# A change to a kernel

A Trainium2 kernel in raw Bass. Each change is traced through the code before it is run; then its result is given, and at the end why.

## The inputs

The reference program's inputs, by name, type and shape:

~~~text
x: float32 [16, 128, 128, 128]
L0_conv_Wf: float32 [128, 128]
L0_conv_bf: float32 [128]
L0_conv_Wi: float32 [128, 128]
L0_conv_bi: float32 [128]
L0_conv_Wd: float32 [128, 128]
L0_conv_bd: float32 [128]
L0_conv_A_real: float32 [64, 7, 7]
L0_conv_A_imag: float32 [64, 7, 7]
L0_conv_B_real: float32 [64, 7, 7]
L0_conv_B_imag: float32 [64, 7, 7]
L1_conv_A_kernel: float32 [128, 7, 7]
L1_conv_B_kernel: float32 [128, 7, 7]
L1_conv_gate_A_kernel: float32 [128, 7, 7]
L1_conv_gate_B_kernel: float32 [128, 7, 7]
L1_conv_W_out: float32 [128, 128]
L1_conv_b_out: float32 [128]
~~~

## The kernel

This version passes the check below. Parts that the changes do not touch are left out, as marked.

~~~python
from contextlib import ExitStack
import numpy as np
import concourse.bass as bass
from concourse import mybir
F32 = mybir.dt.float32
F32R = mybir.dt.float32r
BF16 = mybir.dt.bfloat16
ALU = mybir.AluOpType
ACT = mybir.ActivationFunctionType
AX = mybir.AxisListType
P = 128
B, H, W, C = 16, 128, 128, 128
CH = C // 2
TAPS = 7
G = 32
CG = C // G
WB = 32
NWB = W // WB
TILES = NWB * B
SW = 8
SUBS = WB // SW
HALF = SW * CH
FULL = SW * C
GN_EPS = 1e-5
TINY = 2.0 ** -63
def view(ap, *dims):
    return bass.AP(ap.tensor, ap.offset, [list(ap.ap[0])] + [list(d) for d in dims])
def stats_of_x(nc, x, rstd_c, nmr_c, ones_n, mask):
    NPX = B * G
    with ExitStack() as ctx:
# ... lines 31 to 33 left out
        m2 = ctx.enter_context(nc.sbuf_tensor("xm2", [P, NPX], F32))
        mean = ctx.enter_context(nc.sbuf_tensor("xmean", [P, NPX], F32))
        sd = ctx.enter_context(nc.sbuf_tensor("xsd", [P, NPX], F32))
# ... lines 37 to 44 left out
        steps = ctx.enter_context(nc.semaphore("xsteps"))
        block = ctx.enter_context(nc.Block())
        @block.sync
        def _(sp):
            for u in range(2):
                sp.dma_start(img[u][:, :], x[u].rearrange("h w c -> h (w c)")).then_inc(img_in[u], 16)
            with sp.Fori(0, B // 2 - 1) as i:
                for u in range(2):
                    sp.wait_ge(counted, (i * 2 + (u + 1)) * G)
                    src = x[bass.ds(i * 2 + (2 + u), 1)].rearrange("a h w c -> (a h) (w c)")
                    sp.dma_start(img[u][:, :], src).then_inc(img_in[u], 16)
        @block.vector
        def _(v):
            with v.Fori(0, B // 2) as i:
                for u in range(2):
                    v.wait_ge(img_in[u], (i + 1) * 16)
                    for g in range(G):
                        v.bn_stats(st[:, bass.ds(i * 2 + u, 1), g, :],
                                   view(img[u][:, g * CG:g * CG + 1], [C, W], [1, CG])).then_inc(counted, 1)
            n = [0]
            def step(ins):
                ins.then_inc(steps, 1)
                n[0] += 1
                v.wait_ge(steps, n[0])
# ... lines 69 to 71 left out
            step(v.tensor_tensor(dev[:, 1, :], fl[:, :, 4], mps[:, :], ALU.subtract))
            step(v.tensor_copy(mean[:, :], mps[:, :]))
            step(v.tensor_tensor(m2[:, :], fl[:, :, 2], fl[:, :, 5], ALU.add))
            step(v.tensor_tensor(dev[:, :, :], dev[:, :, :], dev[:, :, :], ALU.mult))
            step(v.tensor_tensor(dev[:, 0, :], dev[:, 0, :], dev[:, 1, :], ALU.add))
            step(v.scalar_tensor_tensor(dev[:, 0, :], m2[:, :], 1.0 / (W * CG // 2), dev[:, 0, :],
                                        ALU.mult, ALU.add))
            v.wait_ge(var_ready, 1)
            step(v.tensor_scalar(m2[:, :], vps[:, :], GN_EPS, None, ALU.add))
            v.wait_ge(sd_ready, 1)
            step(v.reciprocal(rs[:, :], sd[:, :]))
            step(v.scalar_tensor_tensor(mean[:, :], mean[:, :], -1.0, rs[:, :], ALU.mult, ALU.mult))
            for src, dst in ((rs, rstd_c), (mean, nmr_c)):
                step(v.tensor_tensor(dev[:, 0, :].rearrange("p (b g) -> p b g", g=G),
                                     src[:, :].rearrange("p (b g) -> p b g", g=G),
                                     view(mask[:, 0:1], [0, B], [1, G]), ALU.mult))
                step(v.reduce_sum(dst[:, :], dev[:, 0, :].rearrange("p (b g) -> p b g", g=G), axis=AX.X))
        @block.tensor
        def _(pe):
            fl = st[:, :, :, :].rearrange("p b g s -> p (b g) s")
            pe.wait_ge(counted, B * G)
            pe.matmul(mps[:, :], ones_n[:, :], fl[:, :, 1], start=True, stop=False)
            pe.matmul(mps[:, :], ones_n[:, :], fl[:, :, 4], start=False, stop=True).then_inc(mean_ready, 1)
            pe.wait_ge(steps, 7)
            pe.matmul(vps[:, :], ones_n[:, :], dev[:, 0, :], start=True, stop=True).then_inc(var_ready, 1)
        @block.scalar
        def _(act):
            act.wait_ge(steps, 8)
            act.activation(sd[:, :], m2[:, :], ACT.Sqrt).then_inc(sd_ready, 1)
def setup(nc, d, s, rows_dram):
    with ExitStack() as ctx:
# ... lines 103 to 105 left out
        kmraw = ctx.enter_context(nc.sbuf_tensor("km_raw", [2 * TAPS * TAPS, 4 * CH], F32))
        kmsign = ctx.enter_context(nc.sbuf_tensor("km_sign", [2 * TAPS * TAPS, 4 * CH], F32))
# ... lines 108 to 110 left out
        steps = ctx.enter_context(nc.semaphore("setup_steps"))
# ... lines 112 to 115 left out
        def _(sp):
            n = 0
            for dst, src in ((taps[:, :, :], d["taps"]), (raw[:, 0, :], d["bf"]), (raw[:, 1, :], d["bi"]),
                             (raw[:, 2, :], d["bd"]), (raw[:, 3, :], d["b_out"]),
                             (kmraw[:, :], d["km"]), (kmsign[:, :], d["km_sign"]),
                             (s["wfi"][:, 0:C], d["Wf"]), (s["wfi"][:, C:2 * C], d["Wi"]), (s["wd"][:, :], d["Wd"]),
                             (s["wout"][:, :], d["W_out"]), (s["ident"][:, :], d["ident"]),
                             (s["mask"][:, :], d["mask"]), (s["apad"][:, :, :], d["apad"])):
# ... lines 124 to 130 stand in the diff
                for r in range(4):
                    sp.dma_start(s["b_d"][k:k + 1, r, :], parts[:, k, 2, :]).then_inc(placed, 16)
                    sp.dma_start(s["b_o"][k:k + 1, r, :], parts[:, k, 3, :]).then_inc(placed, 16)
            sp.dma_start(rows_dram, rows[:, :, :].rearrange("c q n -> c (q n)")).then_inc(rows_out, 16)
            sp.wait_ge(placed, 3 * 10 * 16)
            sp.wait_ge(rows_out, 16)
        @block.vector
        def _(v):
            n = [0]
            def step(ins):
                ins.then_inc(steps, 1)
                n[0] += 1
                v.wait_ge(steps, n[0])
            step(v.memset(s["ones_n"][:, :], 1.0 / (2 * P)))
# ... lines 145 to 149 left out
            step(v.tensor_copy(rows[:, :, 0:3], taps[:, :, 4:7]))
            step(v.tensor_copy(rows[:, :, 252:255], taps[:, :, 0:3]))
            step(v.tensor_scalar(raw[:, 0, :], raw[:, 0, :], 2.0, None, ALU.add))
            step(v.tensor_copy(parts[:, 0, :, :], raw[:, :, :]))
            step(v.tensor_tensor(rest[:, :, :], raw[:, :, :], parts[:, 0, :, :], ALU.subtract))
            step(v.tensor_copy(parts[:, 1, :, :], rest[:, :, :]))
# ... lines 156 to 168 stand in the diff
            return ctx.enter_context(nc.sbuf_tensor(name, shape, dt))
# ... lines 170 to 264 stand in the diff
                        pe.matmul(pZ[:, bank, :], s["ones3"][0:3, :], s["b_fi"][0:3, :, :], start=True, stop=False)
                        for w in (2 * bank, 2 * bank + 1):
                            last = pe.matmul(pZ[:, bank, (w % 2) * 256:(w % 2) * 256 + 256], xnT[par][:, w, :],
                                             s["wfi"][:, :], start=False, stop=w % 2 == 1)
                    last.then_inc(pe_z, 1)
                pe.wait_ge(v_done, vn(sblk, "sp", back=1))
                for bank in range(2):
                    pe.matmul(pD[:, bank, :], s["ones3"][0:3, :], s["b_d"][0:3, :, :], start=True, stop=False)
                    for w in range(4):
                        last = pe.matmul(pD[:, bank, w * C:(w + 1) * C], xnT[par][:, 4 * bank + w, :],
                                         s["wd"][:, :], start=False, stop=w == 3)
                last.then_inc(pe_z, 1)
                for j in range(2):
# ... lines 278 to 287 stand in the diff
                sg = tmp[:, 4:8, :].rearrange("p a n -> p (a n)")
# ... lines 289 to 381 stand in the diff
                step("rx", lambda: tsc(rx, er, -1.0, negx, ALU.add, ALU.mult))
                step("sy", lambda: tts(ep, ss, y, ALU.mult))
                step("snx", lambda: tts(g1, ss, negx, ALU.mult))
                step("syd", lambda: tts(t2, ep, d, ALU.mult))
                step("syt", lambda: tts(t2t2, ep, t, ALU.mult))
# ... lines 387 to 435 stand in the diff
        prep = not (last and cc == CG - 1)
        if not last and cc == 3:
            dve += ["mean", "de", "do", "m2", "dq", "ds", "vs", "ve", "rs"]
            act += ["sq"]
        if prep:
# ... lines 441 to 446 left out
        act += [f"{n}{cc}" for n in ("s1_", "c1_", "sb", "ln")]
    return dve, act
def layer1_conv(nc, x1, hs, rows_dram, s):
    XW = W + 10
    with ExitStack() as ctx:
        def sb(name, shape, dt=F32):
            return ctx.enter_context(nc.sbuf_tensor(name, shape, dt))
        def sem(name):
            return ctx.enter_context(nc.semaphore(name))
        NQ = 3 * TAPS
        xg = sb("xg", [P, B, NWB, CG, WB])
# ... lines 458 to 460 left out
        xn = [sb(f"xn{i}", [P, B, XW]) for i in range(2)]
        xhi = [sb(f"xhi{i}", [P, B, XW], F32R) for i in range(2)]
        xlo = [sb(f"xlo{i}", [P, B, XW], F32R) for i in range(2)]
        og = sb("og", [P, B, NWB, CG, WB])
# ... lines 465 to 477 left out
        pe_zg, pe_zb, pe_ga, pe_mean, pe_var = (sem(n) for n in ("pe_zg", "pe_zb", "pe_ga", "pe_mean", "pe_var"))
        v_done, a_done = sem("cv_done"), sem("ca_done")
        xg_in, t_in = sem("xg_in"), [sem(f"t_in{i}") for i in range(2)]
        hs_out = sem("hs_out")
        first_v, first_a, first_p = sem("first_v"), sem("first_a"), sem("first_p")
        block = ctx.enter_context(nc.Block())
        names = {last: channel_steps(last) for last in (False, True)}
        place = {last: [{n: i + 1 for i, n in enumerate(x)} for x in names[last]] for last in (False, True)}
        KV1, KA1 = (len(x) for x in names[False])
        def vc(g, name, last=False, back=0):
            return g * KV1 + ((1 - back) * KV1 + place[last][0][name])
        def ac(g, name, last=False, back=0):
# ... lines 490 to 499 left out
        def _(sp):
            sp.sem_inc(hs_out, 16)
            def load_group(g):
                src = x1[g] if isinstance(g, int) else x1[bass.ds(g, 1)].rearrange("a h b e c w -> (a h) b e c w")
                sp.dma_start(xg[:, :, :, :, :].rearrange("p b e c w -> p (b e c w)"),
                             src.rearrange("h b e c w -> h (b e c w)")).then_inc(xg_in, 16)
            def load_taps(c, par):
                base = rows_dram[bass.ds(c, 1), :]
                src = bass.AP(base.tensor, base.offset, [[1, P], [256, NQ], [1, P]])
                sp.dma_start(traw[par][:, :, :], src).then_inc(t_in[par], 16)
# ... lines 510 to 512 left out
            def do(g, last):
                for cc in range(CG):
                    if cc == 2 and not last:
                        sp.wait_ge(v_done, vc(g, "hr2"))
# ... lines 517 to 520 left out
                sp.wait_ge(v_done, vc(g, "ob3", last))
                dst = (hs[g] if isinstance(g, int) else hs[bass.ds(g, 1)].rearrange("a h b e c w -> (a h) b e c w"))
# ... lines 523 to 525 left out
            sp.wait_ge(hs_out, 16 * (G + 1))
        @block.tensor
        def _(pe):
            pe.sem_inc(pe_zg, 8)
            pe.sem_inc(pe_zb, 8)
            pe.sem_inc(pe_ga, 2)
            pe.sem_inc(pe_mean, 1)
            pe.sem_inc(pe_var, 1)
# ... lines 534 to 554 left out
            def do(g, last):
                for cc in range(CG):
                    par = cc % 2
                    if cc == 0:
                        pe.wait_ge(v_done, vc(g, "tl3", back=1))
                        pe.wait_ge(a_done, ac(g, "ga3", back=1))
                    else:
                        pe.wait_ge(v_done, vc(g, f"tl{cc - 1}", last))
                        pe.wait_ge(a_done, ac(g, f"ga{cc - 1}", last))
                    conv(pG, 0, par, range(3))
                    if cc == 3 and not last:
                        pe.wait_ge(v_done, vc(g, "bt3_2"))
                        mean_mm().then_inc(pe_mean, 1)
                    conv(pG, 0, par, range(3, 5))
                    if cc == 3 and not last:
                        pe.wait_ge(v_done, vc(g, "vs"))
# ... lines 571 to 573 left out
                    if cc == 3 and not last:
                        pe.wait_ge(v_done, vc(g, "ve"))
                    pe.wait_ge(v_done, vc(g, "bt3_3", back=1) if cc == 0 else vc(g, f"bt3_{cc - 1}", last))
                    conv(pB, TAPS, par, range(3))
                    pe.wait_ge(a_done, ac(g, f"z0_{cc}", last))
# ... lines 579 to 586 left out
        def _(act):
            def split(par, tick):
                tick("xh", lambda: act.activation(xhi[par][:, :, :].rearrange("p b w -> p (b w)"),
                                                  xn[par][:, :, :].rearrange("p b w -> p (b w)"), ACT.Copy))
                tick("th", lambda: act.activation(thi[par][:, :, :].rearrange("p q m -> p (q m)"),
                                                  traw[par][:, 0:2 * TAPS, :].rearrange("p q m -> p (q m)"), ACT.Copy))
# ... lines 593 to 596 left out
            split(0, lambda name, f: f().then_inc(first_a, 1))
            act.sem_inc(a_done, KA1)
            def do(g, last):
                for cc in range(CG):
                    nxt = (cc + 1) % 2
                    def step(name, f):
                        f().then_inc(a_done, 1)
                    if cc == 3 and not last:
                        act.wait_ge(v_done, vc(g, "ve"))
                        step("sq", lambda: act.activation(sq[:, :], ve[:, :], ACT.Sqrt))
                    if not (last and cc == CG - 1):
                        act.wait_ge(v_done, vc(g, f"hr{cc}", last))
# ... lines 609 to 611 left out
                    for k in range(4):
                        act.wait_ge(pe_zg, chan(g, cc) * 4 + (k + 1))
                        if k == 0:
                            act.wait_ge(v_done, vc(g, "bt3_3", back=1) if cc == 0 else vc(g, f"bt3_{cc - 1}", last))
# ... lines 616 to 618 left out
                    act.wait_ge(v_done, vc(g, f"at{cc}", last))
                    step("s1", lambda: act.activation(s1[:, :, :], at[:, :, :], ACT.Sigmoid))
                    step("c1", lambda: act.activation(c1[:, :, :], at[:, :, :], ACT.Sigmoid, scale=-1.0))
                    act.wait_ge(v_done, vc(g, f"bt3_{cc}", last))
                    step("sb", lambda: act.activation(lns[:, :], bt[:, :], ACT.Sigmoid, scale=-1.0))
                    act.wait_ge(a_done, ac(g, f"sb{cc}", last))
# ... lines 625 to 627 left out
        def _(v):
            tts, tsc = v.tensor_tensor, v.scalar_tensor_tensor
# ... lines 630 to 643 left out
            def norm(cc, par, step):
                src = view(xg[:, 0, 0, cc, 0:1], [NWB * CG * WB, B], [CG * WB, NWB], [1, WB])
# ... lines 646 to 655 left out
            def first(name, f):
# ... lines 657 to 673 left out
            v.sem_inc(v_done, KV1)
            def do(g, last):
                done = [0]
                order = names[last][0]
                def step(name, f, follows=True):
                    assert order[done[0]] == name, (order[done[0]], name)
                    v.wait_ge(v_done, g * KV1 + (KV1 + done[0] - (0 if follows else 1)))
                    f().then_inc(v_done, 1)
                    done[0] += 1
                for cc in range(CG):
                    par, nxt = cc % 2, (cc + 1) % 2
                    if cc == 3 and not last:
# ... lines 686 to 690 left out
                        v.wait_ge(a_done, ac(g, "sq"))
                        step("rs", rs_)
                    if not (last and cc == CG - 1):
                        v.wait_ge(pe_ga, chan(g, cc))
                        norm((cc + 1) % CG, nxt, lambda name, f: step(f"{name}{cc}", f))
                        v.wait_ge(a_done, ac(g, f"th{cc}", last))
# ... lines 697 to 702 left out
                    v.wait_ge(a_done, ac(g, f"ga{cc}", last))
                    step(f"at{cc}", lambda: tts(at[:, :, :], sga[:, :, :], apad_of(c), ALU.mult))
                    v.wait_ge(a_done, ac(g, f"c1_{cc}", last))
# ... lines 706 to 714 left out
                    v.wait_ge(a_done, ac(g, f"ln{cc}", last))
# ... lines 716 to 727 left out
def layer1_out(nc, x1, hs, y, s):
    with ExitStack() as ctx:
        def sb(name, shape, dt=F32):
            return ctx.enter_context(nc.sbuf_tensor(name, shape, dt))
        def sem(name):
            return ctx.enter_context(nc.semaphore(name))
        ht = [sb(f"ht{i}", [P, C, WB]) for i in range(2)]
        xt = [sb(f"x1t{i}", [P, C, WB]) for i in range(2)]
        yt = [sb(f"yt{i}", [P, WB, C]) for i in range(2)]
        hT = [sb(f"hT{i}", [P, 4, P]) for i in range(2)]
        pT = [ctx.enter_context(nc.psum_tensor(f"dT{i}", [P, 512], F32)) for i in range(2)]
        pO = [ctx.enter_context(nc.psum_tensor(f"dO{i}", [P, 512], F32)) for i in range(2)]
        NQD = WB // 4
        h_in, x_in, y_out = ([sem(f"{n}{i}") for i in range(2)] for n in ("h_in", "x1_in", "y_out"))
        pe_T, pe_O, a_done, v_done = sem("pe_T"), sem("pe_O"), sem("da_done"), sem("dv_done")
# ... lines 743 to 750 left out
        def _(sp):
            for u in range(2):
                sp.sem_inc(y_out[u], 16)
            with sp.Fori(0, NWB) as wb:
# ... lines 755 to 759 left out
                def store(b, u):
                    sp.wait_ge(v_done, (wb * B + b) * NQD + (2 + NQD))
                    sp.dma_start(y[bass.ds(b, 1), :, bass.ds(wb * WB, WB), :].rearrange("a h w c -> (a h) (w c)"),
                                 yt[u][:, :, :].rearrange("p w c -> p (w c)")).then_inc(y_out[u], 16)
                for u in range(2):
                    load(u, u)
                with sp.Fori(0, B // 2 - 1) as ip:
                    for u in range(2):
                        store(ip * 2 + u, u)
                        load(ip * 2 + (2 + u), u)
                for u in range(2):
                    store(B - 2 + u, u)
            for u in range(2):
                sp.wait_ge(y_out[u], 16 * (TILES // 2 + 1))
        @block.tensor
        def _(pe):
            pe.sem_inc(pe_O, 2)
            def body(pair, n, u, k):
                r = k % 2
                if k == 0:
                    pe.wait_ge(h_in[u], (pair + 1) * 16)
                pe.wait_ge(a_done, n + 1)
                for w in range(4):
                    last = pe.transpose(pT[r][:, w * P:(w + 1) * P], ht[u][:, :, 4 * k + w], s["ident"][:, :])
                last.then_inc(pe_T, 1)
                pe.wait_ge(v_done, n + 1)
                pe.matmul(pO[r][:, :], s["ones3"][0:3, :], s["b_o"][0:3, :, :], start=True, stop=False)
                pe.wait_ge(a_done, n + 3)
                for w in range(4):
                    last = pe.matmul(pO[r][:, w * C:(w + 1) * C], hT[r][:, w, :], s["wout"][:, :], start=False, stop=w == 3)
                last.then_inc(pe_O, 1)
            tiles(pe, body)
        @block.scalar
        def _(act):
            act.sem_inc(a_done, 2)
            def body(pair, n, u, k):
                r = k % 2
                act.wait_ge(pe_T, n + 1)
                act.wait_ge(pe_O, n + 1)
                act.activation(view(hT[r][:, 0, P - 1:P], [P, 4], [-1, P]),
                               pT[r][:, :].rearrange("p (w h) -> p w h", h=P), ACT.Copy).then_inc(a_done, 1)
            tiles(act, body)
        @block.vector
        def _(v):
            v.sem_inc(v_done, 2)
            def body(pair, n, u, k):
                r = k % 2
                if k == 0:
                    v.wait_ge(x_in[u], (pair + 1) * 16)
                    v.wait_ge(y_out[u], (pair + 1) * 16)
                v.wait_ge(pe_O, n + 3)
                v.tensor_tensor(yt[u][:, 4 * k:4 * k + 4, :], view(xt[u][:, 0, 4 * k:4 * k + 1], [1, 4], [WB, C]),
                                pO[r][:, :].rearrange("p (w c) -> p w c", c=C), ALU.add).then_inc(v_done, 1)
            tiles(v, body)
PHASES = 4
def build(nc, d, y):
    with ExitStack() as ctx:
# ... lines 817 to 823 stand in the diff
            "b_d": sb("b_d", [3, 4, C], BF16), "b_o": sb("b_o", [3, 4, C], BF16),
            "apad": sb("apad", [P, C, 8]), "rstd": sb("rstd", [C, B]), "nmr": sb("nmr", [C, B]),
        }
        rows_dram = nc.dram_tensor("rows_dram", (C, 3 * TAPS * 256), F32).ap()
        x1 = nc.dram_tensor("x1", (G, H, B, NWB, CG, WB), F32).ap()
        hs = nc.dram_tensor("hs", (G, H, B, NWB, CG, WB), F32).ap()
        setup(nc, d, s, rows_dram)
        stats_of_x(nc, d["x"], s["rstd"], s["nmr"], s["ones_n"], s["mask"])
# ... lines 832 to 834 left out
def constants():
# ... lines 836 to 841 left out
    sign = np.ones((2 * TAPS * TAPS, 4 * CH), np.float32)
    sign[TAPS * TAPS:, CH:2 * CH] = -1
    sign[TAPS * TAPS:, 3 * CH:] = -1
    mask = (np.arange(C)[:, None] // CG == np.arange(G)[None]).astype(np.float32)
    return {"basis": basis, "km_sign": sign, "ident": np.eye(P, dtype=np.float32), "mask": mask}
# ... lines 847 to 869 left out
~~~

## The check

Each version is built for the chip and then run in the instruction-level simulator with its race detector on. The run must end, and the outputs must be finite and agree with the reference within bounds. A version can fail by a data race, a semaphore race, a deadlock, NaN or inf, wrong values, a read of memory that it has not written, or a refusal by the build. The simulator fills memory that was never written with NaN and refuses most reads of bytes that still belong to an earlier tile.

## Change 1, to the kernel above

~~~diff
--- before.py
+++ after.py
@@ -124,7 +124,7 @@
                 sp.dma_start(dst, src).then_inc(loaded, 16)
                 n += 16
             assert n == 14 * 16
-            sp.wait_ge(steps, 14)
+            sp.wait_ge(steps, 16)
             for k in range(3):
                 for r in range(2):
                     sp.dma_start(s["b_fi"][k:k + 1, r, :], parts[:, k, 0:2, :].rearrange("p a c -> p (a c)")).then_inc(placed, 16)
@@ -156,13 +156,16 @@
             step(v.tensor_tensor(raw[:, :, :], rest[:, :, :], parts[:, 1, :, :], ALU.subtract))
             step(v.tensor_copy(parts[:, 2, :, :], raw[:, :, :]))
             step(v.tensor_tensor(s["km"][:, :], kmraw[:, :], kmsign[:, :], ALU.mult))
-V_STEPS = ("m1 m2 fs p t d sp bxr bxi t2 g b1 v a1 t4 b2 s0 ep q0 s q er g1 y negx nry rx sy snx syd syt u "
-           "alpha beta w av n1 n2 ax mr mi fm out").split()
+            step(v.tensor_scalar(s["nident"][:, :], s["ident"][:, :], -1.0, None, ALU.mult))
+            step(v.memset(s["half"][:, :], 0.5))
+V_STEPS = ("m1 m2 fs p t d sp e g t2 b2 a1 v t4 s ep q er g1 y negx nry rx sy snx syd syt u "
+           "alpha beta av w n1 n2").split()
 V = {n: i + 1 for i, n in enumerate(V_STEPS)}
 KV = len(V_STEPS)
-A_STEPS = "ev0 ev1 fi0 fi1 sd ln tt d2 t2t2 d4 t4t4".split()
+A_STEPS = "ev0 ev1 fi0 fi1 sd ln tt d2 t2t2 d4 sq4".split()
 A = {n: i + 1 for i, n in enumerate(A_STEPS)}
 KA = len(A_STEPS)
+NSUB = 2 * SUBS
 def layer0(nc, x, x1, basis, s):
     with ExitStack() as ctx:
         def sb(name, shape, dt=F32):
@@ -170,95 +173,107 @@
         def sem(name):
             return ctx.enter_context(nc.semaphore(name))
         xt = [sb(f"xt{i}", [P, WB, C]) for i in range(2)]
-        ot = [sb(f"ot{i}", [P, C, WB]) for i in range(2)]
+        ot = sb("ot", [P, C, WB])
         tab = {n: sb(f"tab_{n}", [P, WB * CH]) for n in ("Ar", "Ai", "A2", "Br", "Bi")}
         xnT = [sb(f"xnT{i}", [P, SW, P]) for i in range(2)]
         fi = [sb(f"fi{i}", [P, SW, 2 * C]) for i in range(2)]
         ld = [sb(f"ld{i}", [P, FULL]) for i in range(2)]
-        NT = 20
+        NT = 21
         tmp = sb("tmp", [P, NT, HALF])
         ebuf = tmp[0:2 * TAPS * TAPS, 12:20, :].rearrange("p a n -> p (a n)").rearrange("p (w h) -> p w h", h=P)
-        m1, m2, bx, sp_, av = (sb(n, [P, FULL]) for n in ("m1", "m2", "bx", "spg", "av"))
+        m1, m2, n1, n2, sp_, vv, av, fm = (sb(n, [P, FULL]) for n in ("m1", "m2", "n1", "n2", "spg", "vv", "av", "fm"))
+        scale, shift = ([sb(f"{n}{i}", [C, 1]) for i in range(2)] for n in ("scale", "shift"))
         pT = ctx.enter_context(nc.psum_tensor("pT", [P, 2, 512], F32))
         pZ = ctx.enter_context(nc.psum_tensor("pZ", [P, 4, 512], F32))
         pD = ctx.enter_context(nc.psum_tensor("pD", [P, 2, 512], F32))
-        x_in, x1_out = [sem(f"x_in{i}") for i in range(2)], [sem(f"x1_out{i}") for i in range(2)]
-        e_in = sem("e_in")
-        pe_xT, pe_z, pe_xn = sem("pe_xT"), sem("pe_z"), sem("pe_xn")
-        v_done, a_done = sem("v_done"), sem("a_done")
-        scale, shift = ([sb(f"{n}{i}", [C, 1]) for i in range(2)] for n in ("scale", "shift"))
+        x_in, x1_out, e_in = [sem(f"x_in{i}") for i in range(2)], sem("x1_out"), sem("e_in")
+        pe_xT, pe_z, pe_xn, pe_bx, pe_m, pe_fin = (sem(n) for n in ("pe_xT", "pe_z", "pe_xn", "pe_bx", "pe_m", "pe_fin"))
+        v_done, a_done, fm_done, out_done = sem("v_done"), sem("a_done"), sem("fm_done"), sem("out_done")
         scale_set = sem("scale_set")
         tab_pe, tab_v, tab_a = sem("tab_pe"), sem("tab_v"), sem("tab_a")
         block = ctx.enter_context(nc.Block())
-        (t, d, tt, d2, t2, t2t2, t4, d4, t4t4, b1, a1, ss, q, er, ep, g1, y, negx, nry, rx) = (
+        (t, d, tt, d2, e, t2, t2t2, t4, d4, sq4, b2, a1, ss, q, er, ep, g1, y, negx, nry, rx) = (
             tmp[:, i, :] for i in range(NT))
         def vn(sblk, name, back=0):
             return sblk * KV + ((2 - back) * KV + V[name])
         def an(sblk, name, back=0):
             return sblk * KA + ((2 - back) * KA + A[name])
-        def xTn(sblk, j):
-            return sblk * 2 + (j + 1)
-        def zn(sblk, j):
-            return sblk * 3 + (j + 1)
         def xnn(sblk, j, back=0):
             return sblk * 2 + (4 - 2 * back + j + 1)
+        def tail_n(sblk, back=0):
+            return sblk + (3 - back)
         TV = 27
         TA = 2
-        def blocks(eng, tables, body):
+        NIT = B * SUBS // NSUB
+        def walk(eng, tables, front, middle, tail):
             with eng.Fori(0, NWB) as wb:
+                def number(ip, k):
+                    return wb * (B * SUBS) + (ip * NSUB + k)
+                def body(ip, last):
+                    for k in range(NSUB):
+                        first = isinstance(ip, int) and ip == 0 and k == 0
+                        middle(wb, number(ip, k), k, None if first else number(ip, k - 1), (k - 1) % NSUB)
+                        if k < NSUB - 1:
+                            front(wb, ip * 2 + (k + 1) // SUBS, wb * (B // 2) + ip, number(ip, k + 1), k + 1)
+                        elif not last:
+                            front(wb, ip * 2 + 2, wb * (B // 2) + ip + 1, number(ip, k + 1), 0)
                 tables(wb)
-                with eng.Fori(0, B // 2) as ip:
-                    for u in range(2):
-                        tile = wb * B + ip * 2 + u
-                        for k in range(SUBS):
-                            body(wb, ip * 2 + u, wb * (B // 2) + ip, tile * SUBS + k, u, k)
+                front(wb, 0, wb * (B // 2), number(0, 0), 0)
+                body(0, False)
+                with eng.Fori(1, NIT - 1) as ip:
+                    body(ip, False)
+                body(NIT - 1, True)
+                tail(number(NIT - 1, NSUB - 1), NSUB - 1)
         @block.sync
         def _(sp):
-            for u in range(2):
-                sp.sem_inc(x1_out[u], 16)
+            sp.sem_inc(x1_out, 16)
             with sp.Fori(0, NWB) as wb:
                 def load(b, u):
                     sp.dma_start(xt[u][:, :, :].rearrange("p w c -> p (w c)"),
                                  x[bass.ds(b, 1), :, bass.ds(wb * WB, WB), :].rearrange("a h w c -> (a h) (w c)")
                                  ).then_inc(x_in[u], 16)
-                def store(b, u):
-                    sp.wait_ge(v_done, vn((wb * B + b) * SUBS + 3, "out"))
+                def store(b):
+                    sp.wait_ge(out_done, tail_n((wb * B + b) * SUBS + SUBS - 1))
                     dst = x1[:, :, bass.ds(b, 1), bass.ds(wb, 1), :, :].rearrange("g h a e c w -> h g (a e c w)")
-                    sp.dma_start(dst, ot[u][:, :, :].rearrange("p (g c) w -> p g (c w)", g=G)).then_inc(x1_out[u], 16)
+                    sp.dma_start(dst, ot[:, :, :].rearrange("p (g c) w -> p g (c w)", g=G)).then_inc(x1_out, 16)
                 sp.wait_ge(tab_pe, wb * 4 + 1)
                 sp.dma_start(ebuf, basis[:, bass.ds(wb * WB, WB), :]).then_inc(e_in, 16)
                 for u in range(2):
                     load(u, u)
                 with sp.Fori(0, B // 2 - 1) as ip:
                     for u in range(2):
-                        store(ip * 2 + u, u)
+                        store(ip * 2 + u)
                         load(ip * 2 + (2 + u), u)
                 for u in range(2):
-                    store(B - 2 + u, u)
-            for u in range(2):
-                sp.wait_ge(x1_out[u], 16 * (TILES // 2 + 1))
+                    store(B - 2 + u)
+            sp.wait_ge(x1_out, 16 * (TILES + 1))
         @block.tensor
         def _(pe):
             pe.sem_inc(pe_xn, 4)
+            pe.sem_inc(pe_fin, 2)
+            pe.sem_inc(pe_m, 2)
             pe.sem_inc(tab_pe, 1)
             def tables(wb):
                 pe.wait_ge(e_in, (wb + 1) * 16)
-                pe.wait_ge(a_done, an(wb * (B * SUBS), "fi1", back=1))
+                pe.wait_ge(out_done, tail_n(wb * (B * SUBS), back=1))
                 for j in range(4):
                     pe.wait_ge(tab_v, wb * TV + (4 * j + 1))
                     for w in range(SW):
                         last = pe.matmul(pZ[:, w // 2, (w % 2) * 256:(w % 2) * 256 + 256],
                                          ebuf[:, j * SW + w, :], s["km"][:, :], start=True, stop=True)
                     last.then_inc(tab_pe, 1)
-            def body(wb, b, pair, sblk, u, k):
-                par = k % 2
-                if k == 0:
+                pe.wait_ge(tab_v, wb * TV + (16 + 1))
+            def front(wb, b, pair, sblk, k):
+                par, u, kt = k % 2, k // SUBS, k % SUBS
+                if kt == 0:
                     pe.wait_ge(x_in[u], (pair + 1) * 16)
+                pe.wait_ge(v_done, vn(sblk, "v", back=1))
                 for j in range(2):
-                    pe.wait_ge(v_done, vn(sblk, "m2", back=1))
                     for w in range(4):
-                        last = pe.transpose(pT[:, j, w * P:(w + 1) * P], xt[u][:, k * SW + 4 * j + w, :], s["ident"][:, :])
+                        last = pe.transpose(pT[:, j, w * P:(w + 1) * P], xt[u][:, kt * SW + 4 * j + w, :], s["ident"][:, :])
                     last.then_inc(pe_xT, 1)
+                pe.wait_ge(fm_done, tail_n(sblk, back=2))
+                pe.wait_ge(out_done, tail_n(sblk, back=2))
                 for j in range(2):
                     pe.wait_ge(a_done, an(sblk, f"ev{j}"))
                     for bank in (2 * j, 2 * j + 1):
@@ -278,10 +293,45 @@
                     for w in range(4):
                         last = pe.transpose(pT[:, j, w * P:(w + 1) * P], xnT[par][:, 4 * j + w, :], s["ident"][:, :])
                     last.then_inc(pe_xn, 1)
-            blocks(pe, tables, body)
+            def part(ap, i):
+                return view(ap[:, i * CH:i * CH + 1], [C, SW], [1, CH])
+            def complex_sum(ps, a, b):
+                pe.matmul(ps[:, 0, :], s["ident"][:, :], part(a, 0), start=True, stop=False)
+                pe.matmul(ps[:, 0, :], s["nident"][:, :], part(b, 1), start=False, stop=True)
+                pe.matmul(ps[:, 1, :], s["ident"][:, :], part(a, 1), start=True, stop=False)
+                return pe.matmul(ps[:, 1, :], s["ident"][:, :], part(b, 0), start=False, stop=True)
+            def m_sum(sblk):
+                pe.wait_ge(v_done, vn(sblk, "n2"))
+                complex_sum(pZ, n1, n2).then_inc(pe_m, 1)
+            def add_up(k, srcs, start, stop):
+                u, kt = k // SUBS, k % SUBS
+                for j in range(2):
+                    for src in srcs:
+                        rhs = (xt[u][:, kt * SW + 4 * j:kt * SW + 4 * j + 4, :].rearrange("p w c -> p (w c)") if src is xt
+                               else src[:, j * 512:(j + 1) * 512])
+                        last = pe.matmul(pZ[:, 2 + j, :], s["ident"][:, :], rhs, start=start and src is srcs[0],
+                                         stop=stop and src is srcs[-1])
+                return last
+            def middle(wb, sblk, k, before, kb):
+                pe.wait_ge(a_done, an(sblk, "fi1"))
+                if before is not None:
+                    m_sum(before)
+                pe.wait_ge(v_done, vn(sblk, "m2"))
+                complex_sum(pT, m1, m2).then_inc(pe_bx, 1)
+                if before is not None:
+                    add_up(kb, (av, xt), True, False)
+                    pe.wait_ge(fm_done, tail_n(before))
+                    add_up(kb, (fm,), False, True).then_inc(pe_fin, 1)
+            def tail(sblk, k):
+                m_sum(sblk)
+                add_up(k, (av, xt), True, False)
+                pe.wait_ge(fm_done, tail_n(sblk))
+                add_up(k, (fm,), False, True).then_inc(pe_fin, 1)
+            walk(pe, tables, front, middle, tail)
         @block.scalar
         def _(act):
             act.sem_inc(a_done, 2 * KA)
+            act.sem_inc(out_done, 2)
             def tables(wb):
                 act.wait_ge(tab_v, wb * TV + (1 + 19))
                 mag = tmp[:, 0:4, :].rearrange("p a n -> p (a n)")
@@ -289,93 +339,139 @@
                 act.activation(mag, tab["A2"][:, :], ACT.Sqrt).then_inc(tab_a, 1)
                 act.wait_ge(tab_a, wb * TA + 1)
                 act.activation(sg, mag, ACT.Sigmoid).then_inc(tab_a, 1)
-            def body(wb, b, pair, sblk, u, k):
-                par = k % 2
-                if k == 0:
+            def front(wb, b, pair, sblk, k):
+                par, u, kt = k % 2, k // SUBS, k % SUBS
+                if kt == 0:
                     for src, dst in ((s["rstd"], scale), (s["nmr"], shift)):
                         act.activation(dst[u][:, :], src[:, bass.ds(b, 1)], ACT.Copy).then_inc(scale_set, 1)
                     act.wait_ge(scale_set, (pair * 2 + u) * 2 + 2)
                 for j in range(2):
-                    act.wait_ge(pe_xT, xTn(sblk, j))
+                    act.wait_ge(pe_xT, sblk * 2 + (j + 1))
                     act.wait_ge(pe_xn, xnn(sblk, 1, back=2))
                     act.activation(xnT[par][:, 4 * j:4 * j + 4, :].rearrange("p a n -> p (a n)"), pT[:, j, :], ACT.Identity,
-                                   bias=shift[u][:, :], scale=scale[u][:, :]
-                                   ).then_inc(a_done, 1)
-                act.wait_ge(v_done, vn(sblk, "out", back=2))
+                                   bias=shift[u][:, :], scale=scale[u][:, :]).then_inc(a_done, 1)
+                act.wait_ge(fm_done, tail_n(sblk, back=2))
                 for j in range(2):
-                    act.wait_ge(pe_z, zn(sblk, j))
+                    act.wait_ge(pe_z, sblk * 3 + (j + 1))
                     act.activation(fi[par][:, 4 * j:4 * j + 4, :].rearrange("p a n -> p (a n)"),
                                    pZ[:, 2 * j:2 * j + 2, :].rearrange("p a n -> p (a n)"), ACT.Sigmoid).then_inc(a_done, 1)
-                act.wait_ge(pe_z, zn(sblk, 2))
+                act.wait_ge(pe_z, sblk * 3 + 3)
                 act.activation(ld[par][:, :], pD[:, :, :].rearrange("p a n -> p (a n)"), ACT.Sigmoid, scale=-1.0).then_inc(a_done, 1)
                 act.wait_ge(a_done, an(sblk, "sd"))
                 act.activation(ld[par][:, :], ld[par][:, :], ACT.Ln, bias=s["tiny"][:, :]).then_inc(a_done, 1)
-                for name, src, dst in (("t", t, tt), ("d", d, d2), ("t2", t2, t2t2), (None, d2, d4), ("t4", t4, t4t4)):
+            def take(sblk, k):
+                kt = k % SUBS
+                act.wait_ge(pe_fin, tail_n(sblk))
+                if kt == 0:
+                    act.wait_ge(x1_out, sblk * (16 // SUBS) + 16)
+                act.activation(view(ot[:, 0, kt * SW:kt * SW + 1], [1, SW], [WB, C]),
+                               pZ[:, 2:4, :].rearrange("p a (w c) -> p (a w) c", c=C), ACT.Copy).then_inc(out_done, 1)
+            def middle(wb, sblk, k, before, kb):
+                for name, src, dst in (("t", t, tt), ("d", d, d2), ("t2", t2, t2t2), (None, d2, d4)):
                     if name:
                         act.wait_ge(v_done, vn(sblk, name))
-                    act.wait_ge(a_done, an(sblk, "d2")) if name is None else None
+                    else:
+                        act.wait_ge(a_done, an(sblk, "d2"))
                     act.activation(dst, src, ACT.Square).then_inc(a_done, 1)
-            blocks(act, tables, body)
+                act.wait_ge(v_done, vn(sblk, "t4"))
+                act.activation(sq4, t4, ACT.Square, bias=s["half"][:, :]).then_inc(a_done, 1)
+                if before is not None:
+                    take(before, kb)
+            walk(act, tables, front, middle, take)
         @block.vector
         def _(v):
             v.sem_inc(v_done, 2 * KV)
+            v.sem_inc(fm_done, 2)
             v.sem_inc(tab_v, 1)
-            def body(wb, b, pair, sblk, u, k):
-                par = k % 2
+            tts, tsc = v.tensor_tensor, v.scalar_tensor_tensor
+            def tables(wb):
+                count = [0]
+                def step(ins, wait=True):
+                    ins.then_inc(tab_v, 1)
+                    count[0] += 1
+                    if wait:
+                        v.wait_ge(tab_v, wb * TV + (1 + count[0]))
+                mag, sg, rc = (tmp[:, 4 * i:4 * i + 4, :].rearrange("p a n -> p (a n)") for i in range(3))
+                Ar, Ai, A2 = tab["Ar"][:, :], tab["Ai"][:, :], tab["A2"][:, :]
+                v.wait_ge(v_done, vn(wb * (B * SUBS), "n2", back=1))
+                for j in range(4):
+                    v.wait_ge(tab_pe, wb * 4 + (2 + j))
+                    for i, name in enumerate(("Ar", "Ai", "Br", "Bi")):
+                        step(v.tensor_scalar(tab[name][:, j * HALF:(j + 1) * HALF].rearrange("p (w c) -> p w c", c=CH),
+                                             view(pZ[:, 0, i * CH:i * CH + 1], [256, SW], [1, CH]),
+                                             1.0 if i < 2 else 0.1, None, ALU.mult), wait=i == 3)
+                step(tts(rc, Ai, Ai, ALU.mult), wait=False)
+                step(tts(A2, Ar, Ar, ALU.mult))
+                step(tsc(A2, A2, 1e-8, rc, ALU.add, ALU.add))
+                v.wait_ge(tab_a, wb * TA + 2)
+                step(v.tensor_scalar(mag, mag, 1e-8, None, ALU.add))
+                step(v.reciprocal(rc, mag))
+                step(tsc(rc, sg, 0.95, rc, ALU.mult, ALU.mult))
+                step(tts(Ar, Ar, rc, ALU.mult), wait=False)
+                step(tts(Ai, Ai, rc, ALU.mult))
+                step(tts(rc, Ai, Ai, ALU.mult), wait=False)
+                step(tts(A2, Ar, Ar, ALU.mult))
+                step(tts(A2, A2, rc, ALU.add), wait=False)
+                assert count[0] == TV
+            def pair(ap):
+                return view(ap, [CH, SW], [0, 2], [1, CH])
+            def w2c(ap):
+                return view(ap, [C, SW], [CH, 2], [1, CH])
+            def banks(ps):
+                return view(ps[:, 0, 0:1], [CH, SW], [512, 2], [1, CH])
+            def wc(ap):
+                return ap.rearrange("p (w c) -> p w c", c=C)
+            def apply_f(sblk, k):
+                v.wait_ge(pe_m, tail_n(sblk))
+                v.wait_ge(pe_fin, tail_n(sblk, back=1))
+                tts(w2c(fm[:, :]), view(fi[k % 2][:, 0, 0:1], [2 * C, SW], [CH, 2], [1, CH]), banks(pZ), ALU.mult).then_inc(fm_done, 1)
+            def front(*_):
+                pass
+            def middle(wb, sblk, k, before, kb):
+                par, u, kt = k % 2, k // SUBS, k % SUBS
                 last = [0]
                 def step(name, ins_fn, follows=False):
                     assert V_STEPS[last[0]] == name, name
                     v.wait_ge(v_done, sblk * KV + (2 * KV + last[0] - (0 if follows else 1)))
                     ins_fn().then_inc(v_done, 1)
                     last[0] += 1
-                cols = slice(k * HALF, (k + 1) * HALF)
-                def both(ap):
-                    return view(ap, [CH, SW], [0, 2], [1, CH])
-                def w2c(ap):
-                    return view(ap, [C, SW], [CH, 2], [1, CH])
-                def part(ap, i):
-                    return view(ap[:, i * CH:i * CH + 1], [C, SW], [1, CH])
-                def h3(ap):
-                    return view(ap, [CH, SW], [1, CH])
+                cols = slice(kt * HALF, (kt + 1) * HALF)
                 Ar, Ai, A2, Br, Bi = (tab[n][:, cols] for n in ("Ar", "Ai", "A2", "Br", "Bi"))
-                f_full = fi[par][:, :, 0:C]
                 i_full = fi[par][:, :, C:2 * C]
                 fr, fim = fi[par][:, :, 0:CH], fi[par][:, :, CH:C]
                 xn = pT[:, :, :].rearrange("p a n -> p (a n)")
-                tts, tsc = v.tensor_tensor, v.scalar_tensor_tensor
-                M1, M2, BX, SP, AV = (z[:, :] for z in (m1, m2, bx, sp_, av))
-                if u == 0 and k == 0:
+                M1, M2, N1, N2, SP, VV, AV = (z[:, :] for z in (m1, m2, n1, n2, sp_, vv, av))
+                if before is None:
                     v.wait_ge(tab_v, wb * TV + (TV + 1))
                 v.wait_ge(pe_xn, xnn(sblk, 1))
-                step("m1", lambda: tts(w2c(M1), w2c(xn), both(Br), ALU.mult), True)
-                step("m2", lambda: tts(w2c(M2), w2c(xn), both(Bi), ALU.mult))
+                step("m1", lambda: tts(w2c(M1), w2c(xn), pair(Br), ALU.mult), True)
+                step("m2", lambda: tts(w2c(M2), w2c(xn), pair(Bi), ALU.mult))
                 v.wait_ge(a_done, an(sblk, "fi1"))
-                step("fs", lambda: tts(h3(b1), fr, fim, ALU.add))
-                step("p", lambda: tts(h3(a1), fr, fim, ALU.mult))
-                step("t", lambda: tts(t, b1, Ar, ALU.mult))
+                step("fs", lambda: tts(b2.rearrange("p (w c) -> p w c", c=CH), fr, fim, ALU.add))
+                step("p", lambda: tts(a1.rearrange("p (w c) -> p w c", c=CH), fr, fim, ALU.mult))
+                step("t", lambda: tts(t, b2, Ar, ALU.mult))
                 step("d", lambda: tts(d, a1, A2, ALU.mult))
                 v.wait_ge(a_done, an(sblk, "ln"))
                 step("sp", lambda: tsc(SP, ld[par][:, :], -1.0, pD[:, :, :].rearrange("p a n -> p (a n)"), ALU.mult, ALU.max))
-                step("bxr", lambda: tts(part(BX, 0), part(M1, 0), part(M2, 1), ALU.subtract))
-                step("bxi", lambda: tts(part(BX, 1), part(M1, 1), part(M2, 0), ALU.add))
+                if before is not None:
+                    apply_f(before, kb)
                 v.wait_ge(a_done, an(sblk, "tt"))
-                step("t2", lambda: tsc(t2, d, -2.0, tt, ALU.mult, ALU.add))
-                step("g", lambda: tts(SP.rearrange("p (w c) -> p w c", c=C), SP.rearrange("p (w c) -> p w c", c=C), i_full, ALU.mult))
-                step("b1", lambda: tts(b1, t2, d, ALU.mult))
-                step("v", lambda: tts(BX, SP, BX, ALU.mult))
+                step("e", lambda: tts(e, tt, d, ALU.subtract))
+                step("g", lambda: tts(wc(SP), wc(SP), i_full, ALU.mult))
+                step("t2", lambda: tts(t2, e, d, ALU.subtract))
+                step("b2", lambda: tts(b2, e, d, ALU.mult))
                 step("a1", lambda: tts(a1, t2, t, ALU.mult))
+                v.wait_ge(pe_bx, sblk + 1)
+                step("v", lambda: tts(w2c(VV), w2c(SP), banks(pT), ALU.mult))
                 v.wait_ge(a_done, an(sblk, "t2t2"))
                 step("t4", lambda: tsc(t4, d2, -2.0, t2t2, ALU.mult, ALU.add))
-                step("b2", lambda: tts(b1, b1, d2, ALU.add))
-                step("s0", lambda: tsc(ss, tt, 1.0, t, ALU.add, ALU.add))
+                step("s", lambda: tsc(ss, t, 1.0, e, ALU.add, ALU.add))
                 v.wait_ge(a_done, an(sblk, "d4"))
                 step("ep", lambda: tsc(ep, t4, 1.0, d4, ALU.add, ALU.mult))
-                v.wait_ge(a_done, an(sblk, "t4t4"))
-                step("q0", lambda: tsc(q, t4t4, 1.0, t4, ALU.add, ALU.add))
-                step("s", lambda: tts(ss, ss, d, ALU.subtract))
-                step("q", lambda: tts(q, q, d4, ALU.subtract))
+                v.wait_ge(a_done, an(sblk, "sq4"))
+                step("q", lambda: tsc(q, sq4, 0.75, d4, ALU.add, ALU.subtract))
                 step("er", lambda: tsc(er, t, 1.0, d, ALU.add, ALU.mult))
-                step("g1", lambda: tts(g1, q, b1, ALU.mult))
+                step("g1", lambda: tts(g1, q, b2, ALU.mult))
                 step("y", lambda: tts(y, q, a1, ALU.mult))
                 step("negx", lambda: tsc(negx, ep, -1.0, g1, ALU.add, ALU.add))
                 step("nry", lambda: tsc(nry, er, -1.0, y, ALU.add, ALU.mult))
@@ -387,49 +483,13 @@
                 step("u", lambda: tts(nry, nry, g1, ALU.add))
                 step("alpha", lambda: tts(rx, rx, t2, ALU.subtract))
                 step("beta", lambda: tts(t2t2, t2t2, nry, ALU.subtract))
-                step("w", lambda: tts(w2c(SP), both(t2t2), w2c(BX), ALU.mult), True)
-                step("av", lambda: tts(w2c(AV), both(rx), w2c(BX), ALU.mult))
-                step("n1", lambda: tts(w2c(M1), w2c(SP), both(Ar), ALU.mult))
-                step("n2", lambda: tts(w2c(M2), w2c(SP), both(Ai), ALU.mult))
-                step("ax", lambda: tts(AV, AV, xt[u][:, k * SW:(k + 1) * SW, :].rearrange("p w c -> p (w c)"), ALU.add))
-                step("mr", lambda: tts(part(SP, 0), part(M1, 0), part(M2, 1), ALU.subtract))
-                step("mi", lambda: tts(part(SP, 1), part(M1, 1), part(M2, 0), ALU.add))
-                step("fm", lambda: tts(SP.rearrange("p (w c) -> p w c", c=C), SP.rearrange("p (w c) -> p w c", c=C), f_full, ALU.mult), True)
-                if k == 0:
-                    v.wait_ge(x1_out[u], (pair + 1) * 16)
-                step("out", lambda: tts(ot[u][:, :, k * SW:(k + 1) * SW], view(SP, [1, C], [C, SW]),
-                                        view(AV, [1, C], [C, SW]), ALU.add), True)
+                v.wait_ge(pe_fin, tail_n(sblk, back=1))
+                step("av", lambda: tts(w2c(AV), pair(rx), w2c(VV), ALU.mult))
+                step("w", lambda: tts(w2c(SP), pair(t2t2), w2c(VV), ALU.mult))
+                step("n1", lambda: tts(w2c(N1), w2c(SP), pair(Ar), ALU.mult), True)
+                step("n2", lambda: tts(w2c(N2), w2c(SP), pair(Ai), ALU.mult))
                 assert last[0] == KV
-            def build_tables(wb):
-                count = [0]
-                def step(ins, wait=True):
-                    ins.then_inc(tab_v, 1)
-                    count[0] += 1
-                    if wait:
-                        v.wait_ge(tab_v, wb * TV + (1 + count[0]))
-                mag, sg, rc = (tmp[:, 4 * i:4 * i + 4, :].rearrange("p a n -> p (a n)") for i in range(3))
-                Ar, Ai, A2 = tab["Ar"][:, :], tab["Ai"][:, :], tab["A2"][:, :]
-                v.wait_ge(v_done, vn(wb * (B * SUBS), "out", back=1))
-                for j in range(4):
-                    v.wait_ge(tab_pe, wb * 4 + (2 + j))
-                    for i, name in enumerate(("Ar", "Ai", "Br", "Bi")):
-                        step(v.tensor_scalar(tab[name][:, j * HALF:(j + 1) * HALF].rearrange("p (w c) -> p w c", c=CH),
-                                             view(pZ[:, 0, i * CH:i * CH + 1], [256, SW], [1, CH]),
-                                             1.0 if i < 2 else 0.1, None, ALU.mult), wait=i == 3)
-                step(v.tensor_tensor(rc, Ai, Ai, ALU.mult), wait=False)
-                step(v.tensor_tensor(A2, Ar, Ar, ALU.mult))
-                step(v.scalar_tensor_tensor(A2, A2, 1e-8, rc, ALU.add, ALU.add))
-                v.wait_ge(tab_a, wb * TA + 2)
-                step(v.tensor_scalar(mag, mag, 1e-8, None, ALU.add))
-                step(v.reciprocal(rc, mag))
-                step(v.scalar_tensor_tensor(rc, sg, 0.95, rc, ALU.mult, ALU.mult))
-                step(v.tensor_tensor(Ar, Ar, rc, ALU.mult), wait=False)
-                step(v.tensor_tensor(Ai, Ai, rc, ALU.mult))
-                step(v.tensor_tensor(rc, Ai, Ai, ALU.mult), wait=False)
-                step(v.tensor_tensor(A2, Ar, Ar, ALU.mult))
-                step(v.tensor_tensor(A2, A2, rc, ALU.add), wait=False)
-                assert count[0] == TV
-            blocks(v, build_tables, body)
+            walk(v, tables, front, middle, apply_f)
 def channel_steps(last):
     dve, act = [], []
     for cc in range(CG):
@@ -817,7 +877,7 @@
         def sb(name, shape, dt=F32):
             return ctx.enter_context(nc.sbuf_tensor(name, shape, dt))
         s = {
-            "ident": sb("ident", [P, P]), "mask": sb("mask", [C, G]), "ones_n": sb("ones_n", [P, P]),
+            "ident": sb("ident", [P, P]), "nident": sb("nident", [P, P]), "half": sb("half", [P, 1]), "mask": sb("mask", [C, G]), "ones_n": sb("ones_n", [P, P]),
             "ones3": sb("ones3", [3, P], BF16), "tiny": sb("tiny", [P, 1]),
             "wfi": sb("wfi", [C, 2 * C]), "wd": sb("wd", [C, C]), "wout": sb("wout", [C, C]),
             "km": sb("km", [2 * TAPS * TAPS, 4 * CH]), "b_fi": sb("b_fi", [3, 2, 2 * C], BF16),
~~~

### Trace

1. Hunks in order.
   - Setup: `wait_ge(steps, 14)` becomes 16, and two vector steps write `nident` and `half`.
   - Step lists: `V_STEPS` and `A_STEPS` are rewritten, and `NSUB = 8`.
   - `layer0` buffers: one `ot`; new `n1 n2 vv fm`; 21 tmp slots.
   - Semaphores: `x1_out`, `pe_bx`, `pe_m`, `pe_fin`, `fm_done`, `out_done`.
   - `walk` replaces `blocks`, giving front, middle and tail.
   - Sync: stores wait on `out_done`.
   - Tensor: `complex_sum` into pT and pZ banks 0,1; `add_up` into pZ banks 2,3.
   - Scalar: `take` copies pZ banks 2,3 to `ot`.
   - Vector: `apply_f` and a reordered middle.
   - `build`: declares `nident` and `half`.

2. Setup count. The vector steps printed before the change number 10, and four more lie in left-out lines to make 14. Two more make 16, which matches the new wait. `nident` reads `ident`, an entry in the load list; the vector's wait on `loaded` is in left-out lines. Both new buffers are written there, under those names, before `layer0` runs.

3. Space. In `layer0` one `ot` goes (16 KiB), three net FULL buffers come (12 KiB), and one tmp slot (2 KiB), so usage falls by 2 KiB. The two persistent buffers add about 516 bytes. That growth is small; the totals of `setup`, `stats_of_x` and `layer1_conv` cannot be formed from the printed lines.

4. Step names. The vector middle calls m1 m2 fs p t d sp e g t2 b2 a1 v t4 s ep q er g1 y negx nry rx sy snx syd syt u alpha beta av w n1 n2. This equals `V_STEPS`, 34 names. Act's front makes 6 increments and its middle 5, which equals 11 names. Assertions hold.

5. Does a non-following step read a result only one step old? `step` without `follows` waits for all but the latest predecessor. g (index 8) needs sp, and count 7 covers it. t2 (9) needs e, count 8. g1 (18) needs q, count 17. alpha (28) needs syd, count 27. w (31) needs beta, count 30. n1 follows, and n2 waits for 32, which includes w. These close.

6. Algebra. `e = tt - d`, `t2 = e - d = tt - 2d`, and `b2 = e*d` equals the old `t2*d + d2`. `sq4 = (t4+0.5)^2`, plus 0.75 gives `t4^2 + t4 + 1`, so q is the same. The output is av + xt + f*m, as before.

7. Semaphore arithmetic. `tail_n(s)` is s+3; `fm_done`, `out_done`, `pe_m` and `pe_fin` start at 2, so s+3 means block s is done and `back=2` means s-2. In `take`, `x1_out >= sblk*4 + 16`: block 8 (tile 2) needs 48, that is 16 plus two stores. The single `ot` is protected.

8. Could the new pipeline deadlock? Trip s=2 on tensor: `front(2)` needs v(1), fm(0), out(0). Act's `take(0)` sits in its middle(1) after sq4(1), which needs t4(1). Vector reaches t4(1) after `pe_bx >= 2`, issued in tensor middle(1), before front(2). `apply_f(0)` needs `pe_m` 3, from the same middle. av(1) needs pe_fin(0), issued there too. No cycle. Sync's load of tile 2 waits only for out(3), while tensor needs it at block 8.

9. pT. m1 and m2 read it; tensor waits `vn(sblk, "m2")` before `complex_sum(pT, ...)`. Vector waits `pe_bx` before v, and front(s+1) waits v(s) before its transposes. m1 and m2 buffers are rewritten only after v, hence after that sum. This closes.

10. pZ banks 0,1. front(s) waits fm(s-2) before writing. `m_sum(before)` follows the wait on fi1(s), act's last pZ gate read of that block. `apply_f` waits `pe_m`. `n1` and `n2` are rewritten after av's pe_fin(s-1) wait; the Trainium skill's TensorE page says matmuls complete in program order, so the earlier sum has finished reading. This closes.

11. pZ banks 2,3 in the loop. act's `take(b)` reads them; the next tensor writes are front(b+2), which waits `out_done` with `back=2`, that is out(b). Then middle(s) runs `add_up(s-1)` after front(s) required out(s-2). The loop relies on a front standing between successive `add_up` calls.

12. The same banks at the end of a column. In wb=0, `body(7, True)` ends with k=7: middle(63) runs and no front follows. Tensor middle(63) waits fi1(63), n2(62), m2(63), then `add_up` for 62, waits fm_done 65 (block 62), finishes it, and raises pe_fin to 65. Then `tail(63, 7)` runs:
   `m_sum(sblk)`, which waits n2(63);
   `add_up(k, (av, xt), True, False)`, writing pZ banks 2 and 3.
   The last `out_done` wait on tensor was in front(63): tail_n(63, back=2) = 64, block 61. Is `take(62)`, reading banks 2,3, ordered before this write?

13. Follow every route. `take(62)` is issued by act in middle(63) after sq4(63), waiting pe_fin 65. It signals only `out_done`. Vector's middle(63) waits sq4(63) before q, and pe_fin 65 before av, then runs w, n1, n2. None of those waits follows completion of `take(62)`; sq4 precedes it on act. Vector never waits on `out_done`. So n2(63), which releases tensor's tail, does not imply that `take(62)` has read. The `fm_done` wait in tail comes after the first write, and would add nothing about act.

14. Does the first write truly hit the read bytes? `take` reads `pZ[:, 2:4, :]` on all partitions. `add_up` writes `pZ[:, 2 + j, :]`, j=0,1, with start on the first matmul. They are the same banks and partitions, tensor write against scalar read. The Trainium skill's PSUM page says such engines on one bank and quadrant at once collide with no arbitration. In practice four vector steps separate the two, so likely timing would keep values right, but nothing orders them. This repeats for every wb.

15. Column boundary otherwise. Tensor `tables` waits out(63) before pZ. Sync's ebuf load over tmp slots 12 to 19 follows store(15), hence out(63) and n2(63); mag and rc use slots 0 to 11 after n2. These hold.

16. Weighing. Algebra, counts and liveness hold. The unordered pair is `take(62)` against the tail's `add_up(63)` on pZ banks 2,3, present in the dependence graph on every schedule and exposed to the race detector. Forecast: a data race at the end of the first column.

Verdict before the run: it fails with a data race (chance of passing: 9 in 100).

### Result

The version failed with a data race.

~~~text
PsumBankConflict: PSUM bank conflict (core 0): PE WRITE(pZ) and the earlier Activation READ(pZ) both use PSUM bank 4, partitions 0-31, and nothing orders them: the earlier instruction is Activation instruction #802 and engine PE is only synchronized with Activation instructions through #801.
Prior Instruction I-4605 : ACT Activation wait:S[pe_fin]>=R[Activation_tmp_4602] out=[dt.float32@ot_set+16:[[4096, 128], [1, 8], [32, 128]]] in=[dt.float32@pZ_set+1024:[[2048, 128], [1, 1024]], 0, 1, 0] func=ActivationFunctionType.Copy  update:S[out_done]++1
Current Instruction I-2969 :  PE Matmult out=[dt.float32@pZ_set+1024:[[2048, 128], [1, 512]]] in=[dt.float32@av_set:[[1024, 128], [1, 512]], dt.float32@ident_set:[[128, 128], [1, 128]]] start_tensor_calc=True stop_tensor_calc=False tile_size=(128, 128) tile_position=(0, 0) 
~~~

## Trying a fix

Steps 12 to 14 found it: PSUM bank 4 is bank 2 of `pZ`, Activation instruction #802 is `take(62)`, and the PE Matmult on `av` opens `add_up(63)` in `tail`. The tail must wait on `out_done` for the block before; only there does no front separate two sums.

~~~diff
--- before.py
+++ after.py
@@ -325,4 +325,5 @@
             def tail(sblk, k):
                 m_sum(sblk)
+                pe.wait_ge(out_done, tail_n(sblk, back=1))
                 add_up(k, (av, xt), True, False)
                 pe.wait_ge(fm_done, tail_n(sblk))
~~~

For block 63 the wait asks for 65, which `out_done` reaches exactly when `take(62)` completes. That copy needs only `pe_fin` 65, raised in tensor `middle(63)`, and a store already due, so no cycle arises. Banks 0 and 1 are covered by the `fm_done` wait of `middle(63)`. The next `tables` waits for block 63. The main risk is a second fault in later columns or phases, hidden because the run stopped here. Chance of passing: 87 in 100.

The patched version passed the check.

The run confirms that the added wait orders the tail's sum after `take(62)`, so the patch cures the fault; it was not run on a chip. It gives up only the unordered overlap. The forecast's "needs only `pe_fin` 65 ... and a store already due" is false: `take(62)` has kt=2, so it skips the `x1_out` wait, and it stands behind the `t4` wait of block 63. The check reports no other fault.

## Why change 1 failed

A TensorE write and a ScalarE read of one PSUM bank and quadrant must be ordered. The rule comes from the message, and the Trainium skill's PSUM page agrees. Before the change, `pZ` in the block loop was read by the gate sigmoids alone, and the next block's matmuls waited for `ev0` and `ev1`, which the scalar engine issues after them. An overlap on a chip looks unlikely, but was not tested.

The trace in hindsight. The forecast was right. Steps 12 and 13 decided it: the recount gives 64 for the last `out_done` wait (block 61) and 65 for `take(62)`, and no wait that reaches `tail` comes after that read. Step 2's count of 14 and its `loaded` wait rest on left-out lines. Step 14's "likely timing would keep values right" is an estimate that no run tests. The patched version, which differs only in the added wait, bears out steps 8 and 11 for the check.

To carry over. When a software-pipelined loop gains a peeled tail that leaves out the `front` stage, check that the order which each PSUM wait in `front` supplied still holds, through that wait or through another route, before the tail's first write to the same banks.
